# A change to a kernel

A Trainium2 kernel in raw Bass for eight cores. Each change is traced through the code before it is run; then its result is given, and at the end why.

## The inputs

From the reference program:

~~~python
kernel_name = 'mk_seq_preln_d1_jaxref_1024_38ab86'
~~~

The reference program's inputs, by name, type and shape, before any split over the cores:

~~~text
L0_attn_x: float32 [4, 4096, 1024]
L0_attn_log_A: float32 [1024, 64]
L0_attn_B_param: float32 [1024, 64]
L0_attn_C_param: float32 [1024, 64]
L0_attn_D_param: float32 [1024]
L0_attn_log_dt: float32 [1024]
L0_attn_ln_gamma: float32 [1024]
L0_attn_ln_beta: float32 [1024]
L0_attn_W_out: float32 [1024, 1024]
L0_attn_b_out: float32 [1024]
L0_ffn_gate_w: float32 [16, 1024]
L0_ffn_gate_b: float32 [16]
L0_ffn_We1: float32 [16, 1024, 512]
L0_ffn_be1: float32 [16, 512]
L0_ffn_We2: float32 [16, 512, 1024]
L0_ffn_be2: float32 [16, 1024]
L0_ffn_We3: float32 [16, 1024, 512]
L0_ffn_be3: float32 [16, 512]
L0_ffn_ws1: float32 [1024, 1024]
L0_ffn_bs1: float32 [1024]
L0_ffn_ws2: float32 [1024, 1024]
L0_ffn_bs2: float32 [1024]
L0_ffn_ws3: float32 [1024, 1024]
L0_ffn_bs3: float32 [1024]
~~~

## The kernel

This version passes the check below. Parts that the changes do not touch are left out, as marked.

~~~python
import numpy as np
from contextlib import ExitStack
import concourse.bass as bass
import concourse.mybir as mybir
from concourse.bass_utils import run_bass_kernel_spmd
F32 = mybir.dt.float32
I32 = mybir.dt.int32
AF = mybir.ActivationFunctionType
ALU = mybir.AluOpType
AXX = mybir.AxisListType.X
D, N, Q, TOK = 1024, 64, 128, 2048
NT = TOK // 128
NB = 64
EPS = 1e-5
NE, IC = 16, 512
NSLOT = 47
NID = 48
W1C, W2C = 9216, 5120
SKIP = 4096.0
E2S = 132
S_SUM, S_SQ, S_MU, S_V1, S_S, S_NB, S_Q1, S_MR = 0, 32, 64, 96, 128, 160, 192, 208
S_SUM3, S_SQ3, S_MU3, S_R33 = 224, 240, 256, 272
S_T0, S_T1, S_T2 = 288, 320, 352
LNB = ((0, 2), (2, 6), (6, 12), (12, 20), (20, 28), (28, 32))
RT_OR, RT_SC, RT_T, RT_S1, RT_S2, RT_SEL = 0, 256, 512, 768, 1024, 1280
RT_MX, RT_SM, RT_RS, RT_GS, RT_RK, RT_GT = 1536, 1552, 1568, 1584, 1648, 1712
RT_PT, RT_CA, RT_CB = 1792, 2304, 2688
RT_NBK, RT_IA, RT_IB, RT_BASE, RT_PF = 3072, 3088, 3120, 3152, 3168
RT_EID, RT_EQ, RT_CM = 3200, 3248, 3296
NCONST = 15
BASE = 16512
class Seq:
    def __init__(self, sem):
        self.sem = sem
        self.n = 0
    def up(self):
        self.n += 1
        return self.sem
def sorted_id(s):
    return (s % 3) * 16 + s // 3
def build_nc():
    nc = bass.Bass("TRN2", target_bir_lowering=False)
    def ain(name, shape):
        return nc.dram_tensor(name, shape, F32, kind="ExternalInput").ap()
    def internal(name, shape):
        return nc.dram_tensor(name, shape, F32, kind="Internal").ap()
    xo = ain("xo", [TOK, D]); xg = ain("xg", [TOK, D])
    p1a = ain("p1a", [128, 512]); p1t = ain("p1t", [128, 512])
    p1b = ain("p1b", [128, 512]); p1c = ain("p1c", [128, 512])
    p2a = ain("p2a", [128, 512]); p2t = ain("p2t", [128, 512])
    wot = ain("wot", [D, D])
    gw = ain("gw", [NE, D])
    wc1 = ain("wc1", [NE * 128, W1C]); wc2 = ain("wc2", [NE * 128, W2C])
    ws1 = ain("ws1", [D, D]); ws2 = ain("ws2", [D, D]); ws3 = ain("ws3", [D, D])
    eye = ain("eye", [128, 128]); mk = ain("mk", [128, 128])
    io = ain("io", [128, E2S]); msk32 = ain("msk32", [128, 32])
    jb = ain("jb", [128, 1]); flc = ain("flc", [128, 1])
    lts = ain("lts", [128, 128]); k16 = ain("k16", [128, 16]); i48 = ain("i48", [128, 48])
    erv = ain("erv", [128, 16]); pcl = ain("pcl", [128, 1])
    gamb = ain("gamb", [128, D]); betb = ain("betb", [128, D])
    dcolh = ain("dcolh", [128, 8]); gbb = ain("gbb", [128, NE])
    bs2b = ain("bs2b", [128, D]); boutb = ain("boutb", [128, D])
    bcolh = ain("bcolh", [128, 32])
    out = nc.dram_tensor("out", [TOK, D], F32, kind="ExternalOutput").ap()
    lad = internal("lad", [128, 512])
# ... lines 66 to 72 left out
    with ExitStack() as stack:
        def at(name, off, cols, dt=F32):
            return nc.alloc_sbuf_tensor_at(name, [128, cols], dt, offset=BASE + 4 * off)
        def sem(name):
            return stack.enter_context(nc.semaphore(name))
        U = at("U", 0, 32768)
        GAM = at("GAM", 36864, 1024); BET = at("BET", 37888, 1024); JNK = at("JNK", 38912, 1024)
        GW = at("GW", 39936, 1024)
        P1A = at("P1A", 40960, 512); P1T = at("P1T", 41472, 512); P1B = at("P1B", 41984, 512)
        P1C = at("P1C", 42496, 512); P2A = at("P2A", 43008, 512); P2T = at("P2T", 43520, 512)
        MB = [at("MB%d" % i, 32768 + 3072 * i, 3072) for i in range(2)]
        E2 = [at("E2%d" % i, 38912 + 1056 * i, 1056) for i in range(2)]
        GP = [at("GP%d" % i, 41024 + 1024 * i, 1024) for i in range(4)]
        LAB = [at("LAB%d" % i, 45120 + 1024 * i, 1024) for i in range(2)]
        SEV = at("SEV", 47168, 256); STT = at("STT", 47424, 256)
        CF = at("CF", 47680, 256)
        HB = [at("HB%d" % i, 48192 + 264 * i, 264) for i in range(2)]
        YST = [at("YST%d" % i, 48720 + 512 * i, 512) for i in range(2)]
        LA = at("LA", 49744, 512); CB = at("CB", 50256, 512); A128 = at("A128", 50768, 512)
        MK = at("MK", 51280, 128); IO = at("IO", 51408, E2S); KM = at("KM", 51544, 32)
        JB = at("JB", 51576, 1); FLC = at("FLC", 51584, 1)
        KE = at("KE", 51592, 128); KGB = at("KGB", 51720, NE); bcol = at("bcol", 51736, 32)
        gwT = at("gwT", 51768, 256); STA = at("STA", 52024, 416); LTS = at("LTS", 52440, 128)
        ONE = at("ONE", 52568, 128); K16 = at("K16", 52696, 16); I48 = at("I48", 52712, 48)
        ERV = at("ERV", 52760, 16); PCL = at("PCL", 52776, 1); IDX = at("IDX", 52784, NID, I32)
        POS = at("POS", 52832, 32, I32); WTS = at("WTS", 52864, 32); DCL = at("DCL", 52896, 8)
        ZB = at("ZB", 52904, 256)
        YG = [at("YG%d" % i, 4096 * i, 4096) for i in range(2)]
        WOT = at("WOT", 8192, 8192)
        XT = [at("XT%d" % i, 16384 + 4096 * i, 4096) for i in range(4)]
        XF = [at("XF%d" % i, 40960 + 1024 * i, 1024) for i in range(2)]
        XB1 = [at("XB1%d" % i, 43008 + 1024 * i, 1024) for i in range(2)]
        XL = [at("XL%d" % i, 45056 + 1024 * i, 1024) for i in range(3)]
        BO = at("BO", 48128, 1024); BS2 = at("BS2", 49152, 1024)
        WS1 = at("WS1", 32768, 8192); WS3 = [at("WS3%d" % i, 4096 * i, 4096) for i in range(2)]
        WS2 = at("WS2", 8192, 8192)
        HTS = at("HTS", 41984, 4096); SIL = at("SIL", 46080, 1024); ZST = at("ZST", 47104, 2048)
        XFB = at("XFB", 49152, 2048); RT = at("RT", 47104, 4096); LG = at("LG", 50432, 512)
        X1 = [at("X1a", 16384, W1C), at("X1b", 32768, W1C), at("X1c", 5120, W1C)]
        X2 = [at("X2a", 25600, W2C), at("X2b", 0, W2C), at("X2c", 41984, W2C)]
        XTE = at("XTE", 30720, 1024)
        XS = [at("XS0", 31744, 1024), at("XS1", 49152, 1024)]
        YB = [at("YB0", 50176, 1024), at("YB1", 47104, 1024)]
        T1E = at("T1E", 48128, 512); SLE = at("SLE", 48640, 512)
        HE = at("HE", 14336, 512); HTE = at("HTE", 14848, 512)
# ... lines 118 to 124 left out
        PT = [at("PTa", 15360, 1024), at("PTb", 30720, 1024), at("PTc", 31744, 1024)]
        ACC = [at("ACC0", 13312, 1024), at("ACC1", 46080, 1024), at("ACC2", 29696, 1024),
               at("ACC3", 24576, 1024)]
        OST = [at("OST0", 47104, 1024), at("OST1", 50176, 1024)]
        PS = [stack.enter_context(nc.psum_tensor("ps%d" % i, [128, 512], F32))
              for i in range(4)]
        PY = [stack.enter_context(nc.psum_tensor("py%d" % i, [128, 1024], F32))
              for i in range(2)]
        def bank(i):
            return PS[i][:, :] if i < 4 else PY[(i - 4) // 2][:, (i % 2) * 512:(i % 2) * 512 + 512]
        ld_const = sem("ld_const"); ld_p1 = sem("ld_p1"); ld_gam = sem("ld_gam")
        ld_x = [sem("ld_x%d" % i) for i in range(len(LNB))]
# ... lines 137 to 157 left out
        st_f = [sem("st_f%d" % i) for i in range(2)]
        v_seq = sem("v_seq")
        s_exp = sem("s_exp"); v_la = sem("v_la"); v_la2 = sem("v_la2"); s_a128 = sem("s_a128")
        t_gw = sem("t_gw"); v_gw = sem("v_gw"); p_zb = sem("p_zb")
        s_stat = sem("s_stat"); v_rin = sem("v_rin"); s_rt = sem("s_rt")
        v_gm = sem("v_gm"); u_ok = sem("u_ok")
        v_q1 = sem("v_q1"); s_q1 = sem("s_q1"); v_qm = sem("v_qm")
        p_ar = sem("p_ar"); s_e2 = sem("s_e2"); p_gp = sem("p_gp"); s_bt = sem("s_bt")
        t_m = sem("t_m"); v_m = sem("v_m"); t_it = sem("t_it"); s_sv = sem("s_sv")
        v_cf = sem("v_cf"); v_tr = sem("v_tr"); v_sc = sem("v_sc"); v_hb = sem("v_hb")
        t_in = sem("t_in"); s_y = sem("s_y")
        t_ut = sem("t_ut"); v_yd = sem("v_yd"); t_w = sem("t_w"); p_xr = sem("p_xr")
        p_xo = sem("p_xo"); v_x1 = sem("v_x1"); s_s3 = sem("s_s3"); v_rc = sem("v_rc"); s_r3 = sem("s_r3"); v_xf = sem("v_xf")
        p_xb = sem("p_xb"); t_xt = sem("t_xt"); s_xt = sem("s_xt"); t_g = sem("t_g")
        v_lgt = sem("v_lgt"); t_gt = sem("t_gt")
        v_lg = sem("v_lg"); s_ex = sem("s_ex"); v_sel = sem("v_sel"); v_pos = sem("v_pos")
# ... lines 174 to 182 left out
        block = stack.enter_context(nc.Block())
        def x_src(j):
            src = xo if j < NT else xg
            return src[(j % NT) * 128:(j % NT + 1) * 128, :]
        def u_tile(j):
            c = NT + j if j < NT else j - NT
            return U[:, c * 1024:c * 1024 + 1024]
        def batch_of(j):
            return max(k for k in range(len(LNB)) if LNB[k][0] <= j)
        def half_buf(ten, j):
            return ten[:, (j % 2) * 1024:(j % 2) * 1024 + 1024]
        def rows(ten, j):
            return ten[j * 128:(j + 1) * 128, :]
        @block.tensor
        def pe_program(t):
            def tr(dst, src, ident, first, last):
                return t.matmul(dst, src, ident, is_transpose=True, start=first, stop=last,
                                skip_group_check=True)
            t.wait_ge(ld_const, 16 * NCONST)
            for c in range(8):
                ins = tr(PS[2][:, c * 16:(c + 1) * 16], GW[0:16, c * 128:(c + 1) * 128],
                         KE[0:16, 0:16], c == 0, c == 7)
            ins.then_inc(t_gw, 1)
            def kernels(b):
                t.wait_ge(p_gp, b + 1)
# ... lines 208 to 233 left out
            def across(b):
                t.wait_ge(v_sc, b + 1)
                for g in range(4):
                    for nh in range(2):
# ... lines 238 to 245 left out
                ins.then_inc(t_in, 1)
            t.wait_ge(v_gw, 1)
            kernels(0)
            t.wait_ge(u_ok, 2 * NT)
            for b in range(NB):
                if b + 1 < NB:
# ... lines 252 to 255 left out
            across(NB - 1)
            t.wait_ge(v_m, 4 * NB)
            t.wait_ge(s_y, NB)
            def by_features(j):
                t.wait_ge(v_xf, j + 1)
                if j > 0:
                    t.wait_ge(s_xt, j)
                for hb in range(2):
                    for k in range(4):
                        o = (hb * 4 + k) * 128
                        ins = tr(bank(6 + hb)[:, k * 128:(k + 1) * 128], XF[j % 2][:, o:o + 128], KE[:, :],
                                 k == 0, k == 3)
                ins.then_inc(t_xt, 1)
# ... lines 269 to 350 left out
            def rows_by_features(s):
                t.wait_ge(ld_xs[s % 2], 16 * (s // 2 + 1))
                if s == 0:
                    t.wait_ge(v_hs, 24)
                else:
                    t.wait_ge(s_xe, 2 * s)
                for hb in range(2):
                    for k in range(4):
                        o = hb * 512 + k * 128
                        ins = tr(PS[hb][:, k * 128:(k + 1) * 128], XS[s % 2][:, o:o + 128], KE[:, :],
                                 k == 0, k == 3)
                    ins.then_inc(t_xe, 1)
# ... lines 363 to 430 left out
                                       H2[:, u * 512 + k * 128:u * 512 + k * 128 + 128],
                                       V2[hf][:, o:o + 512], start=u == 0, stop=u == 7,
                                       skip_group_check=True)
                ins.then_inc(t_z2, 1)
        @block.scalar
        def act_program(s):
            for j in range(1, 2 * NT, 2):
                s.dma_start(out=u_tile(j), in_=x_src(j)).then_inc(ld_x[batch_of(j)], 16)
            s.wait_ge(ld_p1, 16 * 6)
            for ten in (P1A, P1T, P2A, P2T):
                s.activation(ten[:, :], ten[:, :], AF.Exp).then_inc(s_exp, 1)
            s.wait_ge(v_la, 2)
            s.activation(A128[:, :], A128[:, :], AF.Exp).then_inc(s_a128, 1)
            for k in range(len(LNB)):
                a, e = LNB[k]
                s.wait_ge(ld_x[k], 16 * (e - a))
                for j in range(a, e):
                    if j > 0:
                        s.wait_ge(s_stat, 2 * j)
                    s.activation(JNK[:, :], u_tile(j), AF.Square,
                                 accum_out=STA[:, S_SQ + j:S_SQ + j + 1]).then_inc(s_stat, 1)
                    s.wait_ge(s_stat, 2 * j + 1)
                    s.activation(JNK[:, :], u_tile(j), AF.Copy,
                                 accum_out=STA[:, S_SUM + j:S_SUM + j + 1]).then_inc(s_stat, 1)
                s.wait_ge(v_rin, k + 1)
                s.activation(STA[:, S_S + a:S_S + e], STA[:, S_T1 + a:S_T1 + e], AF.Sqrt).then_inc(s_rt, 1)
            s.wait_ge(v_q1, 1)
            s.activation(STA[:, S_Q1:S_Q1 + 16], STA[:, S_T2:S_T2 + 16], AF.Sqrt).then_inc(s_q1, 1)
            def decays(b):
                s.wait_ge(p_ar, b + 1)
                s.activation(E2[b % 2][:, :], E2[b % 2][:, :], AF.Exp).then_inc(s_e2, 1)
            def entries(b):
                s.wait_ge(ld_lab[b % 2], 16 * (b // 2 + 1))
                if b >= 2:
                    s.wait_ge(t_it, b - 1)
                s.activation(bass.AP(MB[b % 2], 128, [[3072, 128], [192, 16], [1, 64]]), LAB[b % 2][:, :],
                             AF.Exp, scale=JB[:, 0:1]).then_inc(s_bt, 1)
            def outputs(b):
                s.wait_ge(t_in, b + 1)
                if b >= 2:
                    s.wait_ge(st_y[b % 2], 64 * (b // 2))
                s.copy(YST[b % 2][:, :], bass.AP(PY[b % 2], 0, [[1024, 128], [512, 2], [192, 2], [1, 128]])
                       ).then_inc(s_y, 1)
            decays(0)
            decays(1)
            s.wait_ge(u_ok, 2 * NT)
            entries(0)
            entries(1)
            decays(2)
            for b in range(NB):
                s.wait_ge(t_it, b + 1)
                if b > 0:
                    s.wait_ge(v_tr, b)
                s.activation(SEV[:, :], bass.AP(PY[b % 2], 128, [[1024, 128], [512, 2], [192, 2], [1, 64]]),
                             AF.Copy, scale=FLC[:, 0:1]).then_inc(s_sv, 1)
                if b + 3 < NB:
                    decays(b + 3)
                if b > 0:
                    outputs(b - 1)
                if b + 2 < NB:
                    entries(b + 2)
            outputs(NB - 1)
            for ti in range(NT):
                def features(j):
                    s.wait_ge(t_xt, j + 1)
                    for hb in range(2):
                        o = hb * 2048 + (j % 4) * 128
                        ins = s.copy(bass.AP(XT[j // 4], o, [[4096, 128], [512, 4], [1, 128]]), bank(6 + hb))
                    ins.then_inc(s_xt, 1)
                s.wait_ge(v_x1, ti + 1)
# ... lines 501 to 514 left out
            s.wait_ge(v_lg, 1)
            s.activation(RT[:, RT_OR:RT_OR + 256], RT[:, RT_OR:RT_OR + 256], AF.Exp).then_inc(s_ex, 1)
            for u in range(24):
                ic = u % 8
# ... lines 519 to 523 left out
                s.activation(SIL[:, (u % 2) * 512:(u % 2) * 512 + 512], PS[u % 2][:, :], AF.Silu,
                             bias=bcol[:, 8 + ic:9 + ic], scale=1.0).then_inc(s_hs, 1)
                if u == 3:
                    s.wait_ge(t_pref, 1)
                    s.copy(RT[:, RT_PT:RT_PT + 512], bank(7)).then_inc(s_pref, 1)
            def rows_out(s_):
                for hb in range(2):
                    s.wait_ge(t_xe, 2 * s_ + hb + 1)
                    s.copy(XTE[:, hb * 512:hb * 512 + 512], PS[hb][:, :]).then_inc(s_xe, 1)
            rows_out(0)
            for n in range(NSLOT):
# ... lines 535 to 540 left out
                s.wait_ge(t_he, n + 1)
                s.copy(HTE[:, :], bank(4)).then_inc(s_he, 1)
            for u in range(8):
                hf, ic4 = 1 - u // 4, u % 4
# ... lines 545 to 549 left out
                c = 8 + hf * 4 + ic4
                s.activation(SIL2[:, (u % 2) * 512:(u % 2) * 512 + 512], PS[u % 2][:, :], AF.Silu,
                             bias=bcol[:, c:c + 1], scale=1.0).then_inc(s_h2, 1)
        @block.vector
        def dve_program(v):
            seq = Seq(v_seq)
            v.wait_ge(ld_p1, 16 * 6)
            v.tensor_tensor(CB[:, :], P1B[:, :], P1C[:, :], ALU.mult).then_inc(seq.up(), 1)
            v.wait_ge(v_seq, seq.n)
            v.wait_ge(s_exp, 2)
            v.scalar_tensor_tensor(LA[:, :], P1A[:, :], -1.0, P1T[:, :], ALU.mult, ALU.mult).then_inc(v_la, 1)
            v.tensor_tensor(CB[:, :], CB[:, :], P1T[:, :], ALU.mult).then_inc(seq.up(), 1)
            v.wait_ge(v_la, 1)
            v.tensor_scalar_mul(A128[:, :], LA[:, :], 128.0).then_inc(v_la, 1)
            v.wait_ge(s_exp, 4)
            v.scalar_tensor_tensor(P2A[:, :], P2A[:, :], -1.0, P2T[:, :], ALU.mult, ALU.mult).then_inc(v_la2, 1)
            v.wait_ge(t_gw, 1)
            v.memset(gwT[:, :], 0.0).then_inc(seq.up(), 1)
            v.wait_ge(v_seq, seq.n)
            v.tensor_copy(bass.AP(gwT, 0, [[256, 128], [32, 8], [1, 16]]),
                          bass.AP(PS[2], 0, [[512, 128], [16, 8], [1, 16]])).then_inc(v_gw, 1)
            def done(ins):
                ins.then_inc(seq.up(), 1)
                v.wait_ge(v_seq, seq.n)
            def st(c0, k):
                return STA[:, c0 + LNB[k][0]:c0 + LNB[k][1]]
            def variances(k):
                v.wait_ge(s_stat, 2 * LNB[k][1])
                v.tensor_scalar_mul(st(S_MU, k), st(S_SUM, k), 1.0 / D).then_inc(seq.up(), 1)
                done(v.scalar_tensor_tensor(st(S_T0, k), st(S_SUM, k), 1.0 / D / D, st(S_SUM, k), ALU.mult, ALU.mult))
                done(v.scalar_tensor_tensor(st(S_V1, k), st(S_SQ, k), 1.0 / D, st(S_T0, k), ALU.mult,
                                            ALU.subtract))
                done(v.tensor_scalar(st(S_T0, k), st(S_V1, k), 1.0 + EPS, EPS * EPS, ALU.mult, ALU.add))
                v.reciprocal(st(S_T1, k), st(S_T0, k)).then_inc(v_rin, 1)
            def factors(k):
                v.wait_ge(s_rt, k + 1)
                done(v.tensor_tensor(st(S_T1, k), st(S_S, k), st(S_S, k), ALU.mult))
                done(v.tensor_tensor(st(S_T1, k), st(S_T0, k), st(S_T1, k), ALU.mult))
                done(v.tensor_scalar(st(S_T1, k), st(S_T1, k), -0.5, 1.5, ALU.mult, ALU.add))
                done(v.tensor_tensor(st(S_S, k), st(S_S, k), st(S_T1, k), ALU.mult))
            def applied(k):
                for j in range(LNB[k][0], LNB[k][1]):
                    v.scalar_tensor_tensor(u_tile(j), u_tile(j), STA[:, S_MU + j:S_MU + j + 1], GAM[:, :],
                                           ALU.subtract, ALU.mult).then_inc(v_gm, 1)
                for j in range(LNB[k][0], LNB[k][1]):
                    v.wait_ge(v_gm, j + 1)
                    v.scalar_tensor_tensor(u_tile(j), u_tile(j), STA[:, S_S + j:S_S + j + 1], BET[:, :],
                                           ALU.mult, ALU.add).then_inc(u_ok, 1)
            variances(0)
            factors(0)
            v.wait_ge(ld_gam, 32)
            for k in range(len(LNB)):
                if k + 1 < len(LNB):
                    variances(k + 1)
                applied(k)
                if k + 1 < len(LNB):
                    factors(k + 1)
            def q16(c0):
                return STA[:, c0:c0 + 16]
            done(v.tensor_scalar_add(q16(S_T0), q16(S_V1), EPS))
            v.reciprocal(q16(S_T2), q16(S_T0)).then_inc(v_q1, 1)
            v.wait_ge(s_q1, 1)
            done(v.tensor_tensor(q16(S_T1), q16(S_Q1), q16(S_Q1), ALU.mult))
            done(v.tensor_tensor(q16(S_T1), q16(S_T0), q16(S_T1), ALU.mult))
            done(v.tensor_scalar(q16(S_T1), q16(S_T1), -0.5, 1.5, ALU.mult, ALU.add))
            done(v.tensor_tensor(q16(S_Q1), q16(S_Q1), q16(S_T1), ALU.mult))
            done(v.tensor_tensor(q16(S_MR), q16(S_MU), q16(S_Q1), ALU.mult))
            v.tensor_scalar_add(q16(S_Q1), q16(S_Q1), 1.0).then_inc(v_qm, 1)
            v.wait_ge(s_a128, 1)
            v.wait_ge(u_ok, 2 * NT)
            for i in range(2):
                ins = v.memset(HB[i][:, 0:8], 0.0)
            ins.then_inc(v_hb, 1)
            def masked(b):
                for q in range(4):
                    v.wait_ge(t_m, b + 1)
                    if b >= 2:
                        v.wait_ge(t_it, b - 1)
                    v.tensor_tensor(bass.AP(MB[b % 2], q * 192, [[3072, 128], [768, 4], [1, 128]]),
                                    bass.AP(PS[q], 0, [[512, 128], [128, 4], [1, 128]]),
                                    bass.AP(MK, 0, [[128, 128], [0, 4], [1, 128]]), ALU.mult).then_inc(v_m, 1)
            masked(0)
            for b in range(NB):
                if b > 0:
                    v.wait_ge(v_sc, b)
                v.tensor_tensor(bass.AP(CF, 0, [[256, 128], [32, 8], [1, 32]]),
                                bass.AP(A128, b * 8, [[512, 128], [1, 8], [0, 32]]),
                                bass.AP(KM, 0, [[32, 128], [0, 8], [1, 32]]), ALU.mult).then_inc(v_cf, 1)
                if b + 1 < NB:
                    masked(b + 1)
                v.wait_ge(s_sv, b + 1)
                v.transpose(STT[:, :], SEV[:, :]).then_inc(v_tr, 1)
                v.wait_ge(v_tr, b + 1)
                v.wait_ge(v_cf, b + 1)
                if b >= 2:
                    v.wait_ge(t_in, b - 1)
                else:
                    v.wait_ge(v_hb, 1)
                v.tensor_tensor_scan(HB[b % 2][:, 8:264], CF[:, :], STT[:, :], 0.0,
                                     ALU.mult, ALU.add).then_inc(v_sc, 1)
            def direct(tt):
                for dcc in range(8):
                    n = tt * 8 + dcc
                    v.wait_ge(t_ut, n + 1)
                    if dcc == 0:
                        v.wait_ge(ld_yg[tt % 2], 16 * (tt // 2 + 1))
                    yc = YG[tt % 2][:, dcc * 512:dcc * 512 + 512]
                    v.scalar_tensor_tensor(yc, bank(4 + n % 2), DCL[:, dcc:dcc + 1], yc,
                                           ALU.mult, ALU.add).then_inc(v_yd, 1)
            for ti in range(NT):
                if ti % 4 == 0:
                    direct(ti // 4)
                def st(c0):
                    return STA[:, c0 + ti:c0 + ti + 1]
                def done(ins):
                    ins.then_inc(seq.up(), 1)
                    v.wait_ge(v_seq, seq.n)
                v.wait_ge(t_w, ti + 1)
                v.wait_ge(p_xo, ti + 1)
# ... lines 669 to 673 left out
                v.wait_ge(s_s3, 2 * ti + 2)
                v.tensor_scalar(st(S_T0), st(S_SQ3), 1.0 / D, EPS, ALU.mult, ALU.add).then_inc(seq.up(), 1)
                done(v.tensor_scalar_mul(st(S_MU3), st(S_SUM3), 1.0 / D))
                done(v.tensor_tensor(st(S_T1), st(S_MU3), st(S_MU3), ALU.mult))
# ... lines 678 to 686 left out
            def ra(o, dims):
                return bass.AP(RT, o, [[4096, 128]] + dims)
            def over_e(o):
                return ra(o, [[1, 16], [0, 16]])
            def all_e(o):
                return ra(o, [[16, 16], [1, 16]])
            def done(ins):
                ins.then_inc(seq.up(), 1)
                v.wait_ge(v_seq, seq.n)
            c256, c64, c16 = [[1, 256]], [[1, 64]], [[1, 16]]
            v.wait_ge(p_xb, NT)
# ... lines 698 to 710 left out
            def member(i):
                return ra(RT_SC + i, [[16, 16], [4, 4]])
# ... lines 713 to 806 left out
            def rows_out(s):
                v.wait_ge(t_l2, s + 1)
                if s >= 2:
                    v.wait_ge(st_ys[s % 2], 16 * (s // 2))
                y = YB[s % 2]
                for h in range(2):
                    ins = v.tensor_tensor(y[:, h * 512:h * 512 + 512], bank(5 + h),
                                          X2[s % 3][:, 4096 + h * 512:4096 + h * 512 + 512], ALU.add)
                ins.then_inc(v_ye, 1)
# ... lines 816 to 818 left out
            for s in range(NSLOT):
                v.wait_ge(t_l1, s + 1)
                v.tensor_tensor(T1E[:, :], PS[2][:, :], X1[s % 3][:, 8192:8704], ALU.add).then_inc(v_t1, 1)
                if s > 0:
                    v.wait_ge(t_he, s)
                v.tensor_tensor(HE[:, :], PS[3][:, :], X1[s % 3][:, 8704:9216], ALU.add).then_inc(v_t3, 1)
                v.wait_ge(v_t3, s + 1)
                v.wait_ge(s_sl, s + 1)
# ... lines 827 to 830 left out
            def summed(i):
                acc = PT[i % 3] if i < 12 else ACC[i - 12]
                v.wait_ge(ld_g[i % 3], 32 * (i // 3 + 1))
                if i < 12:
                    v.wait_ge(ld_pt[i % 3], 16 * (i // 3 + 1))
                else:
                    v.wait_ge(ld_acc, 64)
                v.scalar_tensor_tensor(acc[:, :], G1[i % 3][:, :], WTS[:, i:i + 1], acc[:, :],
                                       ALU.mult, ALU.add).then_inc(v_ga, 1)
                v.wait_ge(v_ga, i + 1)
                v.scalar_tensor_tensor(acc[:, :], G2[i % 3][:, :], WTS[:, 16 + i:17 + i], acc[:, :],
                                       ALU.mult, ALU.add).then_inc(v_cb, 1)
# ... lines 843 to 863 left out
                v.tensor_tensor(OST[k % 2][:, 512:1024], bank(b + 1), ACC[k][:, 512:1024],
                                ALU.add).then_inc(v_z2, 1)
        @block.gpsimd
        def pool_program(g):
            g.memset(ONE[:, :], 1.0)
            g.memset(ZB[:, :], 0.0).then_inc(p_zb, 1)
            for dst, src in ((P1A, p1a), (P1T, p1t), (P1B, p1b), (P1C, p1c), (P2A, p2a), (P2T, p2t)):
                g.dma_start(out=dst[:, :], in_=src).then_inc(ld_p1, 16)
            def exponents(b):
                if b >= 2:
                    g.wait_ge(t_m, b - 1)
                    g.wait_ge(p_gp, b - 1)
                g.tensor_tensor(bass.AP(E2[b % 2], 0, [[1056, 128], [E2S, 8], [1, E2S]]),
                                bass.AP(LA, b * 8, [[512, 128], [1, 8], [0, E2S]]),
                                bass.AP(IO, 0, [[E2S, 128], [0, 8], [1, E2S]]), ALU.mult).then_inc(p_ar, 1)
            g.wait_ge(v_la, 2)
            g.wait_ge(v_la2, 1)
            g.wait_ge(v_gw, 1)
            g.wait_ge(st_lad, 16)
            g.wait_ge(s_stat, 4 * NT)
            g.wait_ge(u_ok, 2 * NT)
            exponents(0)
            for b in range(NB):
                g.wait_ge(s_e2, b + 1)
                if b >= 4:
                    g.wait_ge(t_in, b - 3)
                g.tensor_tensor(bass.AP(GP[b % 4], 0, [[1024, 128], [128, 8], [1, 128]]),
                                bass.AP(E2[b % 2], 128, [[1056, 128], [E2S, 8], [-1, 128]]),
                                bass.AP(CB, b * 8, [[512, 128], [1, 8], [0, 128]]), ALU.mult).then_inc(p_gp, 1)
                if b + 1 < NB:
                    exponents(b + 1)
            def with_bias(j):
                g.wait_ge(v_x1, j + 1)
                if j >= 2:
                    g.wait_ge(st_xb[j % 2], 16 * (j // 2))
                g.tensor_tensor(XB1[j % 2][:, :], XL[j % 3][:, :], BS2[:, :], ALU.add).then_inc(p_xb, 1)
# ... lines 900 to 928 left out
            def layer1(s):
                i = sorted_id(s)
                g.indirect_dma_start(X1[s % 3][:, :], None, wc1,
                                     bass.IndirectOffsetOnAxis(ap=IDX[:, i:i + 1], axis=0),
                                     bounds_check=last_row, oob_is_err=False).then_inc(ld_e1[s % 3], 16)
            def layer2(s):
                i = sorted_id(s)
                g.indirect_dma_start(X2[s % 3][:, :], None, wc2,
                                     bass.IndirectOffsetOnAxis(ap=IDX[:, i:i + 1], axis=0),
                                     bounds_check=last_row, oob_is_err=False).then_inc(ld_e2[s % 3], 16)
# ... lines 939 to 947 left out
            for q in range(NSLOT):
                if q + 3 < NSLOT:
                    g.wait_ge(v_he, q + 1)
                    layer1(q + 3)
                if 1 <= q and q + 2 < NSLOT:
                    g.wait_ge(v_ye, q)
                    layer2(q + 2)
# ... lines 955 to 960 left out
                for buf, c in ((G1, 0), (G2, 16)):
                    g.indirect_dma_start(buf[i % 3][:, :], None, ysd,
                                         bass.IndirectOffsetOnAxis(ap=POS[:, c + i:c + i + 1], axis=0)
                                         ).then_inc(ld_g[i % 3], 16)
        @block.sync
        def sp_program(y):
            consts = [(KE[:, :], eye), (MK[:, :], mk), (IO[:, :], io), (KM[:, :], msk32), (JB[:, :], jb),
                      (FLC[:, :], flc), (KGB[:, :], gbb), (bcol[:, :], bcolh), (LTS[:, :], lts),
                      (K16[:, :], k16), (I48[:, :], i48), (ERV[:, :], erv), (PCL[:, :], pcl),
                      (DCL[:, :], dcolh)]
            for j in range(0, 2 * NT, 2):
                y.dma_start(out=u_tile(j), in_=x_src(j)).then_inc(ld_x[batch_of(j)], 16)
                if j == 4:
                    for dst, src in ((GAM, gamb), (BET, betb)):
                        y.dma_start(out=dst[:, :], in_=src).then_inc(ld_gam, 16)
            for dst, src in consts:
                y.dma_start(out=dst, in_=src).then_inc(ld_const, 16)
            y.dma_start(out=GW[0:16, :], in_=gw).then_inc(ld_const, 16)
            y.wait_ge(v_la2, 1)
            y.dma_start(out=lad, in_=P2A[:, :]).then_inc(st_lad, 16)
            def steps(b):
                if b >= 2:
                    y.wait_ge(s_bt, b - 1)
                y.dma_start(out=LAB[b % 2][:, :], in_=bass.AP(lad.tensor, b * 1024, [[0, 128], [1, 1024]])
                            ).then_inc(ld_lab[b % 2], 16)
            def weights(ten, src):
                return (bass.AP(ten, 0, [[8192, 128], [1024, 8], [1, 1024]]),
                        bass.AP(src.tensor, 0, [[D, 128], [128 * D, 8], [1, D]]))
            def outputs(b):
                y.wait_ge(s_y, b + 1)
                for q in range(4):
                    y.dma_start(out=bass.AP(ytd.tensor, (b * 16 + q) * TOK, [[128, 16], [4 * TOK, 4], [1, 128]]),
                                in_=bass.AP(YST[b % 2], (32 * q + 16) * 512, [[512, 16], [128, 4], [1, 128]])
                                ).then_inc(st_y[b % 2], 16)
            y.wait_ge(st_lad, 16)
            y.wait_ge(v_gw, 1)
            y.wait_ge(s_stat, 4 * NT)
            y.wait_ge(u_ok, 2 * NT)
            steps(0)
            steps(1)
            for b in range(NB):
                if b + 2 < NB:
                    steps(b + 2)
                if b > 0:
                    outputs(b - 1)
            o, i = weights(WOT, wot)
            y.wait_ge(t_it, NB)
            y.dma_start(out=o, in_=i).then_inc(ld_wo, 16)
            outputs(NB - 1)
            def by_rows(tt):
                y.dma_start(out=bass.AP(YG[tt % 2], 0, [[4096, 128], [512, 8], [1, 512]]),
                            in_=bass.AP(ytd.tensor, tt * 512, [[TOK, 128], [128 * TOK, 8], [1, 512]])
                            ).then_inc(ld_yg[tt % 2], 16)
            def halves(ten, src, hf):
                return (bass.AP(ten, 0, [[4096, 128], [512, 8], [1, 512]]),
                        bass.AP(src.tensor, hf * 512, [[D, 128], [128 * D, 8], [1, 512]]))
            for b2 in range(2):
                y.wait_ge(st_y[b2], 64 * (NB // 2))
            by_rows(0)
            y.wait_ge(p_zb, 1)
            y.dma_start(out=BO[:, :], in_=boutb).then_inc(ld_bb, 16)
            y.dma_start(out=BS2[:, :], in_=bs2b).then_inc(ld_bb, 16)
            for ti in range(3):
                y.dma_start(out=XL[ti][:, :], in_=x_src(ti)).then_inc(ld_xl[ti], 16)
            by_rows(1)
            o, i = weights(WS1, ws1)
            y.dma_start(out=o, in_=i).then_inc(ld_ws1, 16)
            for ti in range(NT):
# ... lines 1029 to 1035 left out
                if ti + 3 < NT:
                    y.dma_start(out=XL[ti % 3][:, :], in_=x_src(ti + 3)).then_inc(ld_xl[ti % 3], 16)
                if ti == 3 or ti == 7:
                    y.wait_ge(t_w, ti + 1)
# ... lines 1040 to 1063 left out
            def down(hf):
                return (bass.AP(V2[hf], 0, [[4096, 128], [1024, 4], [1, 1024]]),
                        bass.AP(ws2.tensor, hf * 512 * D, [[D, 128], [128 * D, 4], [1, D]]))
# ... lines 1067 to 1118 left out
            for b2 in range(2):
                y.wait_ge(st_f[b2], 32)
    return nc
def _consts():
    def row(a):
        return np.tile(np.asarray(a, np.float32)[None, :], (128, 1))
    msk = np.ones((128, 32), np.float32)
    msk[:, 0] = 0.0
    return {"eye": np.eye(128, dtype=np.float32), "mk": np.tril(np.ones((128, 128), np.float32)),
            "io": row(np.arange(E2S) - 64.0), "msk32": msk,
            "jb": (64.0 + np.arange(128, dtype=np.float32))[:, None].copy(),
            "lts": np.triu(np.ones((128, 128), np.float32), 1), "k16": row(128.0 * np.arange(16)),
            "i48": row(np.arange(48)), "erv": row(16.0 - np.arange(16)),
            "pcl": np.arange(128, dtype=np.float32)[:, None].copy()}
def _last_first(a):
    return np.ascontiguousarray(a.reshape(NT, 128, D)[:, ::-1, :]).reshape(TOK, D)
def _by_quads(a):
    return np.ascontiguousarray(a.reshape(256, 4, 2, 32).transpose(1, 3, 0, 2).reshape(128, 512))
def _expert_rows(i):
    w1 = i["L0_ffn_We1"].reshape(16, 8, 128, 512).transpose(0, 2, 1, 3).reshape(16, 128, 4096)
    w3 = i["L0_ffn_We3"].reshape(16, 8, 128, 512).transpose(0, 2, 1, 3).reshape(16, 128, 4096)
    w2 = i["L0_ffn_We2"].reshape(16, 4, 128, 1024).transpose(0, 2, 1, 3).reshape(16, 128, 4096)
    def every(b):
        return np.broadcast_to(b[:, None, :], (16, 128, b.shape[1]))
    a = np.concatenate([w1, w3, every(i["L0_ffn_be1"]), every(i["L0_ffn_be3"])], 2)
    b = np.concatenate([w2, every(i["L0_ffn_be2"])], 2)
    return (np.ascontiguousarray(a.reshape(2048, W1C)), np.ascontiguousarray(b.reshape(2048, W2C)))
def _bcolh(i):
    o = np.zeros((128, 32), np.float32)
    o[:, 8:16] = i["L0_ffn_bs1"].reshape(8, 128).T
    o[:, 16:24] = i["L0_ffn_bs3"].reshape(8, 128).T
    return o
_NC_CACHE = {}
def make_in_maps(i):
# ... lines 1153 to 1155 left out
    dt = np.tile(i["L0_attn_log_dt"][:, None], (1, N))
    def every(a):
        return np.tile(a[None, :], (128, 1))
# ... lines 1159 to 1182 left out
def kernel(**inputs):
    i = {k: np.ascontiguousarray(np.asarray(vv, np.float32)) for k, vv in inputs.items()}
    if "nc" not in _NC_CACHE:
        _NC_CACHE["nc"] = build_nc()
    nc = _NC_CACHE["nc"]
    in_maps = make_in_maps(i)
    res = run_bass_kernel_spmd(nc, in_maps, core_ids=list(range(8)))
    outp = np.empty((4, 4096, D), np.float32)
    for k in range(8):
        b, h = k // 2, k % 2
        outp[b, h * TOK:(h + 1) * TOK, :] = _last_first(np.asarray(res.results[k]["out"]))
    return outp
~~~

## The check

Each version is built for the chip and then run in the instruction-level simulator with its race detector on. The run must end, and the outputs must be finite and agree with the reference within bounds. A version can fail by a data race, a semaphore race, a deadlock, NaN or inf, wrong values, a read of memory that it has not written, or a refusal by the build. The simulator fills memory that was never written with NaN and refuses most reads of bytes that still belong to an earlier tile.

## Change 1, to the kernel above

~~~diff
--- before.py
+++ after.py
@@ -27,7 +27,7 @@
 RT_PT, RT_CA, RT_CB = 1792, 2304, 2688
 RT_NBK, RT_IA, RT_IB, RT_BASE, RT_PF = 3072, 3088, 3120, 3152, 3168
 RT_EID, RT_EQ, RT_CM = 3200, 3248, 3296
-NCONST = 15
+NCONST = 14
 BASE = 16512
 class Seq:
     def __init__(self, sem):
@@ -53,7 +53,7 @@
     wc1 = ain("wc1", [NE * 128, W1C]); wc2 = ain("wc2", [NE * 128, W2C])
     ws1 = ain("ws1", [D, D]); ws2 = ain("ws2", [D, D]); ws3 = ain("ws3", [D, D])
     eye = ain("eye", [128, 128]); mk = ain("mk", [128, 128])
-    io = ain("io", [128, E2S]); msk32 = ain("msk32", [128, 32])
+    io = ain("io", [128, E2S]);
     jb = ain("jb", [128, 1]); flc = ain("flc", [128, 1])
     lts = ain("lts", [128, 128]); k16 = ain("k16", [128, 16]); i48 = ain("i48", [128, 48])
     erv = ain("erv", [128, 16]); pcl = ain("pcl", [128, 1])
@@ -85,11 +85,11 @@
         GP = [at("GP%d" % i, 41024 + 1024 * i, 1024) for i in range(4)]
         LAB = [at("LAB%d" % i, 45120 + 1024 * i, 1024) for i in range(2)]
         SEV = at("SEV", 47168, 256); STT = at("STT", 47424, 256)
-        CF = at("CF", 47680, 256)
+        CF = [at("CF%d" % i, 47680 + 256 * i, 256) for i in range(2)]
         HB = [at("HB%d" % i, 48192 + 264 * i, 264) for i in range(2)]
         YST = [at("YST%d" % i, 48720 + 512 * i, 512) for i in range(2)]
         LA = at("LA", 49744, 512); CB = at("CB", 50256, 512); A128 = at("A128", 50768, 512)
-        MK = at("MK", 51280, 128); IO = at("IO", 51408, E2S); KM = at("KM", 51544, 32)
+        MK = at("MK", 51280, 128); IO = at("IO", 51408, E2S)
         JB = at("JB", 51576, 1); FLC = at("FLC", 51584, 1)
         KE = at("KE", 51592, 128); KGB = at("KGB", 51720, NE); bcol = at("bcol", 51736, 32)
         gwT = at("gwT", 51768, 256); STA = at("STA", 52024, 416); LTS = at("LTS", 52440, 128)
@@ -164,7 +164,7 @@
         v_q1 = sem("v_q1"); s_q1 = sem("s_q1"); v_qm = sem("v_qm")
         p_ar = sem("p_ar"); s_e2 = sem("s_e2"); p_gp = sem("p_gp"); s_bt = sem("s_bt")
         t_m = sem("t_m"); v_m = sem("v_m"); t_it = sem("t_it"); s_sv = sem("s_sv")
-        v_cf = sem("v_cf"); v_tr = sem("v_tr"); v_sc = sem("v_sc"); v_hb = sem("v_hb")
+        v_cf = sem("v_cf"); s_cf = sem("s_cf"); v_cb0 = sem("v_cb0"); v_tr = sem("v_tr"); v_sc = sem("v_sc"); v_hb = sem("v_hb")
         t_in = sem("t_in"); s_y = sem("s_y")
         t_ut = sem("t_ut"); v_yd = sem("v_yd"); t_w = sem("t_w"); p_xr = sem("p_xr")
         p_xo = sem("p_xo"); v_x1 = sem("v_x1"); s_s3 = sem("s_s3"); v_rc = sem("v_rc"); s_r3 = sem("s_r3"); v_xf = sem("v_xf")
@@ -434,13 +434,6 @@
                 ins.then_inc(t_z2, 1)
         @block.scalar
         def act_program(s):
-            for j in range(1, 2 * NT, 2):
-                s.dma_start(out=u_tile(j), in_=x_src(j)).then_inc(ld_x[batch_of(j)], 16)
-            s.wait_ge(ld_p1, 16 * 6)
-            for ten in (P1A, P1T, P2A, P2T):
-                s.activation(ten[:, :], ten[:, :], AF.Exp).then_inc(s_exp, 1)
-            s.wait_ge(v_la, 2)
-            s.activation(A128[:, :], A128[:, :], AF.Exp).then_inc(s_a128, 1)
             for k in range(len(LNB)):
                 a, e = LNB[k]
                 s.wait_ge(ld_x[k], 16 * (e - a))
@@ -456,6 +449,11 @@
                 s.activation(STA[:, S_S + a:S_S + e], STA[:, S_T1 + a:S_T1 + e], AF.Sqrt).then_inc(s_rt, 1)
             s.wait_ge(v_q1, 1)
             s.activation(STA[:, S_Q1:S_Q1 + 16], STA[:, S_T2:S_T2 + 16], AF.Sqrt).then_inc(s_q1, 1)
+            s.wait_ge(ld_p1, 16 * 6)
+            for ten in (P2A, P2T, P1A, P1T):
+                s.activation(ten[:, :], ten[:, :], AF.Exp).then_inc(s_exp, 1)
+            s.wait_ge(v_la, 2)
+            s.activation(A128[:, :], A128[:, :], AF.Exp).then_inc(s_a128, 1)
             def decays(b):
                 s.wait_ge(p_ar, b + 1)
                 s.activation(E2[b % 2][:, :], E2[b % 2][:, :], AF.Exp).then_inc(s_e2, 1)
@@ -471,10 +469,19 @@
                     s.wait_ge(st_y[b % 2], 64 * (b // 2))
                 s.copy(YST[b % 2][:, :], bass.AP(PY[b % 2], 0, [[1024, 128], [512, 2], [192, 2], [1, 128]])
                        ).then_inc(s_y, 1)
+            def carries(b):
+                if b >= 2:
+                    s.wait_ge(v_sc, b - 1)
+                s.copy(bass.AP(CF[b % 2], 1, [[256, 128], [32, 8], [1, 31]]),
+                       bass.AP(A128, b * 8, [[512, 128], [1, 8], [0, 31]])).then_inc(s_cf, 1)
             decays(0)
             decays(1)
+            entries(0)
+            s.wait_ge(s_a128, 1)
+            s.wait_ge(v_cf, 2)
+            carries(0)
+            carries(1)
             s.wait_ge(u_ok, 2 * NT)
-            entries(0)
             entries(1)
             decays(2)
             for b in range(NB):
@@ -489,6 +496,8 @@
                     outputs(b - 1)
                 if b + 2 < NB:
                     entries(b + 2)
+                if b > 0 and b + 1 < NB:
+                    carries(b + 1)
             outputs(NB - 1)
             for ti in range(NT):
                 def features(j):
@@ -553,21 +562,6 @@
         @block.vector
         def dve_program(v):
             seq = Seq(v_seq)
-            v.wait_ge(ld_p1, 16 * 6)
-            v.tensor_tensor(CB[:, :], P1B[:, :], P1C[:, :], ALU.mult).then_inc(seq.up(), 1)
-            v.wait_ge(v_seq, seq.n)
-            v.wait_ge(s_exp, 2)
-            v.scalar_tensor_tensor(LA[:, :], P1A[:, :], -1.0, P1T[:, :], ALU.mult, ALU.mult).then_inc(v_la, 1)
-            v.tensor_tensor(CB[:, :], CB[:, :], P1T[:, :], ALU.mult).then_inc(seq.up(), 1)
-            v.wait_ge(v_la, 1)
-            v.tensor_scalar_mul(A128[:, :], LA[:, :], 128.0).then_inc(v_la, 1)
-            v.wait_ge(s_exp, 4)
-            v.scalar_tensor_tensor(P2A[:, :], P2A[:, :], -1.0, P2T[:, :], ALU.mult, ALU.mult).then_inc(v_la2, 1)
-            v.wait_ge(t_gw, 1)
-            v.memset(gwT[:, :], 0.0).then_inc(seq.up(), 1)
-            v.wait_ge(v_seq, seq.n)
-            v.tensor_copy(bass.AP(gwT, 0, [[256, 128], [32, 8], [1, 16]]),
-                          bass.AP(PS[2], 0, [[512, 128], [16, 8], [1, 16]])).then_inc(v_gw, 1)
             def done(ins):
                 ins.then_inc(seq.up(), 1)
                 v.wait_ge(v_seq, seq.n)
@@ -595,19 +589,42 @@
                     v.wait_ge(v_gm, j + 1)
                     v.scalar_tensor_tensor(u_tile(j), u_tile(j), STA[:, S_S + j:S_S + j + 1], BET[:, :],
                                            ALU.mult, ALU.add).then_inc(u_ok, 1)
+            def gate_weights():
+                v.memset(gwT[:, :], 0.0).then_inc(seq.up(), 1)
+                for i in range(2):
+                    v.memset(CF[i][:, :], 0.0).then_inc(v_cf, 1)
+                    v.memset(HB[i][:, 0:8], 0.0).then_inc(v_hb, 1)
+                v.wait_ge(v_seq, seq.n)
+                v.wait_ge(t_gw, 1)
+                v.tensor_copy(bass.AP(gwT, 0, [[256, 128], [32, 8], [1, 16]]),
+                              bass.AP(PS[2], 0, [[512, 128], [16, 8], [1, 16]])).then_inc(v_gw, 1)
+            def parameters():
+                v.wait_ge(s_exp, 2)
+                v.scalar_tensor_tensor(P2A[:, :], P2A[:, :], -1.0, P2T[:, :], ALU.mult,
+                                       ALU.mult).then_inc(v_la2, 1)
+                v.tensor_tensor(CB[:, :], P1B[:, :], P1C[:, :], ALU.mult).then_inc(seq.up(), 1)
+                v.wait_ge(s_exp, 4)
+                v.scalar_tensor_tensor(LA[:, :], P1A[:, :], -1.0, P1T[:, :], ALU.mult, ALU.mult).then_inc(v_la, 1)
+                v.wait_ge(v_seq, seq.n)
+                v.tensor_tensor(CB[:, :], CB[:, :], P1T[:, :], ALU.mult).then_inc(v_cb0, 1)
+                v.wait_ge(v_la, 1)
+                v.tensor_scalar_mul(A128[:, :], LA[:, :], 128.0).then_inc(v_la, 1)
             variances(0)
             factors(0)
             v.wait_ge(ld_gam, 32)
-            for k in range(len(LNB)):
-                if k + 1 < len(LNB):
-                    variances(k + 1)
+            last = len(LNB) - 1
+            for k in range(last):
+                variances(k + 1)
                 applied(k)
-                if k + 1 < len(LNB):
-                    factors(k + 1)
+                factors(k + 1)
+                if k == 2:
+                    gate_weights()
             def q16(c0):
                 return STA[:, c0:c0 + 16]
             done(v.tensor_scalar_add(q16(S_T0), q16(S_V1), EPS))
             v.reciprocal(q16(S_T2), q16(S_T0)).then_inc(v_q1, 1)
+            parameters()
+            applied(last)
             v.wait_ge(s_q1, 1)
             done(v.tensor_tensor(q16(S_T1), q16(S_Q1), q16(S_Q1), ALU.mult))
             done(v.tensor_tensor(q16(S_T1), q16(S_T0), q16(S_T1), ALU.mult))
@@ -615,37 +632,31 @@
             done(v.tensor_tensor(q16(S_Q1), q16(S_Q1), q16(S_T1), ALU.mult))
             done(v.tensor_tensor(q16(S_MR), q16(S_MU), q16(S_Q1), ALU.mult))
             v.tensor_scalar_add(q16(S_Q1), q16(S_Q1), 1.0).then_inc(v_qm, 1)
-            v.wait_ge(s_a128, 1)
-            v.wait_ge(u_ok, 2 * NT)
-            for i in range(2):
-                ins = v.memset(HB[i][:, 0:8], 0.0)
-            ins.then_inc(v_hb, 1)
             def masked(b):
                 for q in range(4):
                     v.wait_ge(t_m, b + 1)
                     if b >= 2:
                         v.wait_ge(t_it, b - 1)
+                    elif b == 1:
+                        v.wait_ge(u_ok, 2 * NT)
                     v.tensor_tensor(bass.AP(MB[b % 2], q * 192, [[3072, 128], [768, 4], [1, 128]]),
                                     bass.AP(PS[q], 0, [[512, 128], [128, 4], [1, 128]]),
                                     bass.AP(MK, 0, [[128, 128], [0, 4], [1, 128]]), ALU.mult).then_inc(v_m, 1)
             masked(0)
             for b in range(NB):
-                if b > 0:
-                    v.wait_ge(v_sc, b)
-                v.tensor_tensor(bass.AP(CF, 0, [[256, 128], [32, 8], [1, 32]]),
-                                bass.AP(A128, b * 8, [[512, 128], [1, 8], [0, 32]]),
-                                bass.AP(KM, 0, [[32, 128], [0, 8], [1, 32]]), ALU.mult).then_inc(v_cf, 1)
                 if b + 1 < NB:
                     masked(b + 1)
                 v.wait_ge(s_sv, b + 1)
+                if b > 0:
+                    v.wait_ge(v_sc, b)
                 v.transpose(STT[:, :], SEV[:, :]).then_inc(v_tr, 1)
                 v.wait_ge(v_tr, b + 1)
-                v.wait_ge(v_cf, b + 1)
+                v.wait_ge(s_cf, b + 1)
                 if b >= 2:
                     v.wait_ge(t_in, b - 1)
                 else:
-                    v.wait_ge(v_hb, 1)
-                v.tensor_tensor_scan(HB[b % 2][:, 8:264], CF[:, :], STT[:, :], 0.0,
+                    v.wait_ge(v_hb, 2)
+                v.tensor_tensor_scan(HB[b % 2][:, 8:264], CF[b % 2][:, :], STT[:, :], 0.0,
                                      ALU.mult, ALU.add).then_inc(v_sc, 1)
             def direct(tt):
                 for dcc in range(8):
@@ -867,8 +878,12 @@
         def pool_program(g):
             g.memset(ONE[:, :], 1.0)
             g.memset(ZB[:, :], 0.0).then_inc(p_zb, 1)
-            for dst, src in ((P1A, p1a), (P1T, p1t), (P1B, p1b), (P1C, p1c), (P2A, p2a), (P2T, p2t)):
+            g.dma_start(out=GW[0:16, :], in_=gw).then_inc(ld_const, 16)
+            for dst, src in ((P2A, p2a), (P2T, p2t), (P1A, p1a), (P1T, p1t), (P1B, p1b), (P1C, p1c)):
                 g.dma_start(out=dst[:, :], in_=src).then_inc(ld_p1, 16)
+            for dst, src in ((KE, eye), (MK, mk), (IO, io), (JB, jb), (FLC, flc), (KGB, gbb), (bcol, bcolh),
+                             (LTS, lts), (K16, k16), (I48, i48), (ERV, erv), (PCL, pcl), (DCL, dcolh)):
+                g.dma_start(out=dst[:, :], in_=src).then_inc(ld_const, 16)
             def exponents(b):
                 if b >= 2:
                     g.wait_ge(t_m, b - 1)
@@ -876,13 +891,14 @@
                 g.tensor_tensor(bass.AP(E2[b % 2], 0, [[1056, 128], [E2S, 8], [1, E2S]]),
                                 bass.AP(LA, b * 8, [[512, 128], [1, 8], [0, E2S]]),
                                 bass.AP(IO, 0, [[E2S, 128], [0, 8], [1, E2S]]), ALU.mult).then_inc(p_ar, 1)
+            g.wait_ge(ld_const, 16 * NCONST)
+            g.wait_ge(v_la, 1)
+            g.wait_ge(v_gw, 1)
+            g.wait_ge(s_stat, 4 * NT)
+            exponents(0)
+            g.wait_ge(v_cb0, 1)
             g.wait_ge(v_la, 2)
-            g.wait_ge(v_la2, 1)
-            g.wait_ge(v_gw, 1)
             g.wait_ge(st_lad, 16)
-            g.wait_ge(s_stat, 4 * NT)
-            g.wait_ge(u_ok, 2 * NT)
-            exponents(0)
             for b in range(NB):
                 g.wait_ge(s_e2, b + 1)
                 if b >= 4:
@@ -964,18 +980,11 @@
                                          ).then_inc(ld_g[i % 3], 16)
         @block.sync
         def sp_program(y):
-            consts = [(KE[:, :], eye), (MK[:, :], mk), (IO[:, :], io), (KM[:, :], msk32), (JB[:, :], jb),
-                      (FLC[:, :], flc), (KGB[:, :], gbb), (bcol[:, :], bcolh), (LTS[:, :], lts),
-                      (K16[:, :], k16), (I48[:, :], i48), (ERV[:, :], erv), (PCL[:, :], pcl),
-                      (DCL[:, :], dcolh)]
-            for j in range(0, 2 * NT, 2):
+            for j in range(2 * NT):
                 y.dma_start(out=u_tile(j), in_=x_src(j)).then_inc(ld_x[batch_of(j)], 16)
-                if j == 4:
+                if j == 5:
                     for dst, src in ((GAM, gamb), (BET, betb)):
                         y.dma_start(out=dst[:, :], in_=src).then_inc(ld_gam, 16)
-            for dst, src in consts:
-                y.dma_start(out=dst, in_=src).then_inc(ld_const, 16)
-            y.dma_start(out=GW[0:16, :], in_=gw).then_inc(ld_const, 16)
             y.wait_ge(v_la2, 1)
             y.dma_start(out=lad, in_=P2A[:, :]).then_inc(st_lad, 16)
             def steps(b):
@@ -993,9 +1002,6 @@
                                 in_=bass.AP(YST[b % 2], (32 * q + 16) * 512, [[512, 16], [128, 4], [1, 128]])
                                 ).then_inc(st_y[b % 2], 16)
             y.wait_ge(st_lad, 16)
-            y.wait_ge(v_gw, 1)
-            y.wait_ge(s_stat, 4 * NT)
-            y.wait_ge(u_ok, 2 * NT)
             steps(0)
             steps(1)
             for b in range(NB):
@@ -1122,10 +1128,8 @@
 def _consts():
     def row(a):
         return np.tile(np.asarray(a, np.float32)[None, :], (128, 1))
-    msk = np.ones((128, 32), np.float32)
-    msk[:, 0] = 0.0
     return {"eye": np.eye(128, dtype=np.float32), "mk": np.tril(np.ones((128, 128), np.float32)),
-            "io": row(np.arange(E2S) - 64.0), "msk32": msk,
+            "io": row(np.arange(E2S) - 64.0),
             "jb": (64.0 + np.arange(128, dtype=np.float32))[:, None].copy(),
             "lts": np.triu(np.ones((128, 128), np.float32), 1), "k16": row(128.0 * np.arange(16)),
             "i48": row(np.arange(48)), "erv": row(16.0 - np.arange(16)),
~~~

### Trace

1. Hunks in diff order.
- NCONST 15 to 14; input `msk32` and SBUF tensor `KM` go.
- `CF` becomes two buffers at 47680 and 47936.
- New semaphores `s_cf`, `v_cb0`.
- ACT: odd x loads go; the exps of P2A, P2T, P1A, P1T and A128 move behind the statistics loop; `carries` is new; `entries(0)` moves above the `u_ok` wait.
- DVE: the opening block becomes `gate_weights` (at k == 2) and `parameters`; `applied(last)` moves behind them; the waits on `s_a128` and `u_ok` before `masked(0)` go; the CF product goes; `v_sc` is waited for before the transpose.
- Pool: loads GW and the constants; the prologue waits are reordered, `u_ok` and `v_la2` dropped.
- SP: all x loads; constants go; waits on `v_gw`, `s_stat`, `u_ok` go.
- `_consts` loses `msk32`.

2. Constant count. Pool loads GW (1) plus KE, MK, IO, JB, FLC, KGB, bcol, LTS, K16, I48, ERV, PCL, DCL (13), which is 14 increments of 16 = 224 = 16 * NCONST. PE waits for exactly that before its transposes, and so does Pool before `exponents(0)` reads IO. Since only the full total is waited for, completion order among the DMAs does not matter.

3. Do ACT and DVE read constants without a wait of their own? ACT's first use is JB in `entries(0)`, after `decays(0)` waited `p_ar >= 1`, which Pool issues after `ld_const`. DVE reads MK in `masked(0)` after `t_m`, raised by PE behind its `ld_const` wait. Both are ordered.

4. x loads. SP issues j = 0..31, each into `ld_x[batch_of(j)]`; batch sizes are 2, 4, 6, 8, 8, 4, and ACT waits `16 * (e - a)`. Totals agree. GAM and BET give 32 on `ld_gam`, as DVE waits.

5. Startup cycle? ACT batch 0: `s_stat` reaches 4, DVE `variances(0)` gives `v_rin` 1, ACT's Sqrt gives `s_rt` 1, `factors(0)` proceeds. For k = 0..4 DVE runs `variances(k+1)`, `applied(k)`, `factors(k+1)`; at k = 2 `gate_weights` waits `t_gw`, which needs only `ld_const`. After k = 4 all six variances and factors are done. `v_q1` comes before `parameters`, and ACT waits `v_q1` before the exps, so `s_exp >= 2` and 4 are reachable. ACT then waits `v_la >= 2` for A128; DVE issues both `v_la` increments without needing A128's exponential. No cycle here.

6. `parameters`. DVE no longer waits `ld_p1`. P1B and P1C are read after `s_exp >= 2`, and ACT's exps come after its wait for 96 on `ld_p1`, all six loads. The order P2A, P2T, P1A, P1T matches the two waits: 2 covers the P2 pair, 4 the P1 pair. The first CB product carries `seq.up()` and the second waits `v_seq` for it. A128 waits `v_la >= 1`. The Trainium skill's page on VectorE warns that its drain does not make a same-engine read-after-write safe; each such pair here has a semaphore.

7. STA reuse. `q16(S_T0)` overwrites columns 288..303 and `q16(S_T2)` columns 352..367; `applied(5)` afterwards reads only S_MU and S_S of tiles 28..31. Those came from `factors(5)`, closed by `done`. `v_q1` waits stand before `q16(S_Q1)` is used, through `s_q1`. Nothing collides.

8. Pool's memory aliases, in columns. E2[0] is 38912..39968, over JNK and the start of GW: `s_stat >= 64` (32 tiles times 2) and `v_gw` precede it. E2[1] is 39968..41024, over GW and the first 64 of P1A: `v_la` covers P1A's reader. GP0 is 41024..42048, over P1A, P1T and the start of P1B: `v_cb0` follows the last P1T reader, and the P1B reader before it through `v_seq`. GP1 reaches P2A at 43008, GP2 covers P2A and P2T: `st_lad >= 16` says the DMA of P2A ended, and SP issued that after `v_la2`, the reader of P2T. The dropped `v_la2` wait is therefore implied. Is `u_ok` needed by Pool? GAM and BET end at 38912, exactly where E2[0] begins, so no.

9. SP's dropped waits. `steps(0)` and `steps(1)` write LAB at 45120..47168. P2T ends at 44032 and nothing printed of the early phase lives above that up to SEV. The source `lad` is covered by `st_lad`.

10. `entries(0)` and `masked(0)` before `u_ok`. MB[0] is 32768..35840; U ends at 32768 and GAM starts at 36864: disjoint. MB[1] is 35840..38912, which does overlap GAM and BET. ACT calls `entries(1)` only after `s.wait_ge(u_ok, 2 * NT)`, and `masked(1)` has `elif b == 1: v.wait_ge(u_ok, 2 * NT)`. Later b waits `t_it`, itself behind PE's `u_ok` wait. That suspicion closes.

11. CF space. CF[1] is 47936..48192 and HB0 starts at 48192, so it fits. XL[2] (47104..48128) and BO (48128..49152) come later over these bytes; SP issues them after both `st_y` totals, hence after ACT's last output, `t_in` 64 and `v_sc` 64.

12. CF content. The old product gave A128[h] times a mask with zero at column 0. Now `gate_weights` zeroes both buffers (`v_cf` 1 and 2) and `carries(b)` writes columns 1..31 of each 32 from A128 at b * 8; for b = 63 the last column read is 511. Column 0 stays zero for ever. ACT waits `v_cf >= 2` and `s_a128 >= 1` before `carries(0)`. The values are the same. The engine reads and writes SBUF fp32 here, with partitions from dim 0, which is legal.

13. CF rotation. `carries(0)`, `carries(1)` precede the loop. Trip b = 1 issues `carries(2)` with `v_sc >= 1`: scan 0, the last reader of CF[0], is done. Trip 30 issues `carries(31)` with `v_sc >= 30`, scan 29 done. Trip 62 issues `carries(63)` with `v_sc >= 62`, scan 61 done. Scan b waits `s_cf >= b + 1`, and 64 carries are issued in all. Scan b's read of the memset column is also ordered, through ACT's `v_cf` wait.

14. Does `carries` close a cycle? Scan b needs `carries(b)` in ACT trip b - 1, behind `outputs(b-2)`, which waits `t_in >= b - 1`, that is `across(b-2)`, after `v_sc >= b - 1`. That is scans up to b - 2, earlier than scan b. `entries(b+1)` in the same trip waits `t_it >= b` and `ld_lab`, whose `steps(b+1)` needs `s_bt >= b`, met by `entries(b-1)` earlier. Each chain points backwards. PE's trip order is partly left out, but the printed loop calls `across(NB - 1)` after it, consistent with a one-trip lag.

15. STT and HB. Transpose b now waits `v_sc >= b`, so scan b - 1 has read STT; the removed CF wait had carried this. HB memsets now increment `v_hb` twice, and scans 0 and 1 wait 2. `gwT` memset is waited on via `v_seq` before the copy, and PS[2] is read before `v_gw`, which PE waits for before `kernels(0)`.

16. Names. `KM` and `msk32` have no printed use left; `make_in_maps` and some semaphore lines are left out. `v_cb0` differs from the printed `v_cb`. Two more semaphores against the 256 on the core, of which some are reserved, cannot be totalled, but growth is small.

17. Weighing. No fault was found on printed lines. The riskiest new access is the early write over MB[1]'s bytes in `masked(1)`, closed by the `u_ok` wait for 64; next is GP1 over P2A, closed by `st_lad`. The forecast is that the version passes, with residual risk in the left-out lines.

Verdict before the run: it passes the check (chance of passing: 87 in 100).

### Result

The version passed the check. It also gave the right result on a Trainium2 chip.

## Why change 1 passed

A near version failed with a data race:

~~~text
RaceCondition: Single-core race (core 0)
WRITE(STT_65) without proper synchronization with prior op READ(STT_65) which is DVE instruction #147, but this WRITE is only synchronized with DVE instructions through #146.
Prior Instruction I-11295 : DVE TensorScalarPtr out=[dt.float32@HB0_68_set+8:[[264, 128], [1, 256]]] in=[dt.float32@CF0_66_set:[[256, 128], [1, 256]], 0, dt.float32@STT_65_set:[[256, 128], [1, 256]]] op0=AluOpType.mult reverse0=False op1=AluOpType.add reverse1=False apply_transpose=False is_tensor_scalar_addr=False is_scalar_tensor_tensor=True is_tensor_tensor_scan=True negate_second_output=False  update:S[v_sc]++1
[cut]
~~~

From that version to this one:

~~~diff
--- before.py
+++ after.py
@@ -648,4 +648,6 @@
                     masked(b + 1)
                 v.wait_ge(s_sv, b + 1)
+                if b > 0:
+                    v.wait_ge(v_sc, b)
                 v.transpose(STT[:, :], SEV[:, :]).then_inc(v_tr, 1)
                 v.wait_ge(v_tr, b + 1)
~~~

The change replaces one `CF` by two buffers and moves the carry factors to ACT's `carries`. The removed DVE block had `v.wait_ge(v_sc, b)` before the `CF` product. That wait guarded `CF`, and by standing earlier on the same queue it also ordered the next transpose's write of `STT` behind the scan that reads `STT`. `STT` was not doubled, so the guard is still needed. This version keeps it as `if b > 0: v.wait_ge(v_sc, b)` directly before `v.transpose(STT[:, :], SEV[:, :])`.

The near version lacks those two lines, and its message names the pair: the scan I-11295 reads `STT_65` as DVE instruction #147, while the next write is synchronized only through #146. #146 is the first transpose: 145 DVE instructions precede it in the code (54 in `variances` and `factors`, 64 in `applied`, 6 in `gate_weights`, 5 in `parameters`, 8 on `q16`, 8 in `masked`). ACT waits `v_tr` before it refills `SEV`, so `s_sv` tells DVE that a transpose ended and nothing about the scan. `HB0` and `CF0` mark an even trip, and the count makes it trip 0.

The deciding rule is in the message: the detector does not take queue order on DVE as ordering a write behind an earlier read, so reuse of a buffer needs a wait or an explicit drain. The skill's VectorE page warns of the same kind of gap for a read after a write; it does not speak of a write after a read. `GAM` and `BET` under `MB[1]` are held by the `u_ok` waits before `entries(1)` and in `masked(1)`.

The trace in hindsight. The forecast was right. Step 15 decided it: it says transpose b waits `v_sc >= b` and that "the removed CF wait had carried this", which is the near version's fault. Step 17 ranked `MB[1]` as the riskiest access, with `STT` outside its list; the near run shows that `STT` was a real risk.

Two steps have a false detail, and neither changes the forecast. Step 7 says that the `S_MU` and `S_S` columns came from `factors(5)`: `S_MU` is written in `variances(5)`, and the next `done` there waits for it. Step 17 gives the `u_ok` wait as 64: it is `2 * NT`, which is 32. The other totals hold when recounted: 14 constants and 224, 64 on `s_stat`, 64 carries, `CF[1]` ending at 48192.

Steps 10 and 14 leaned on left-out PE lines for `t_it` and the one-trip lag of `across`. The pass settles for the checker the doubts on those lines, on unprinted uses of `KM` and on the number of semaphores. The chip run gave the right result.

To carry over. When a change double-buffers one operand and removes the wait that guarded it, list every other buffer that the same wait protected. A single buffer written by one DVE instruction and read by a later one still needs a wait that covers that reader, or an explicit drain, before the next write.
